# A change to a kernel

A Trainium2 kernel in raw Bass. Each change is traced through the code before it is run; then its result is given, and at the end why.

## The inputs

The reference program's inputs, by name, type and shape:

~~~text
x: float32 [16, 128, 256]
ctx_2048: float32 [16, 128, 256]
g_xattn: float32 [2]
g_ffn: float32 [2]
L0_xattn_time_decay: float32 [256]
L0_xattn_time_first: float32 [256]
L0_ffn_W_q: float32 [256, 128]
L0_ffn_keys: float32 [2, 64, 64]
L0_ffn_down_embed: float32 [512, 256]
L0_ffn_up_embed: float32 [512, 256]
L0_ffn_gate_w: float32 [256, 1024]
L0_ffn_up_w: float32 [256, 1024]
L0_ffn_down_w: float32 [1024, 256]
L1_xattn_Wq: float32 [256, 256]
L1_xattn_Wg: float32 [256, 256]
L1_xattn_bg: float32 [256]
L1_xattn_Wkv: float32 [512, 256]
L1_xattn_Wo: float32 [256, 256]
L1_ffn_expert_bias: float32 [8]
L1_ffn_gate_w: float32 [8, 256]
L1_ffn_w1: float32 [8, 128, 256]
L1_ffn_w2: float32 [8, 256, 128]
L1_ffn_w3: float32 [8, 128, 256]
L1_ffn_sw1: float32 [128, 256]
L1_ffn_sw2: float32 [256, 128]
L1_ffn_sw3: float32 [128, 256]
~~~

## The kernel

This version passes the check below. Parts that the changes do not touch are left out, as marked.

~~~python
from contextlib import ExitStack
import concourse.bass as bass
from concourse import mybir
ALU = mybir.AluOpType
ACT = mybir.ActivationFunctionType
F32 = mybir.dt.float32
F32R = mybir.dt.float32r
BF16 = mybir.dt.bfloat16
U32 = mybir.dt.uint32
AX_X = mybir.AxisListType.X
P = 128
NSEQ = 16
D = 256
C = D // P
GT = 4
GN = GT * P
NG = NSEQ // GT
NK = 64
TOPK = 8
NEXP = 512
EC = NEXP // P
HEADS = 16
HD = D // HEADS
HC = HEADS // C
KVW = P + HC
INTER = 1024
IC = INTER // P
NE = 8
LN_EPS = 1e-5
Z_EPS = 1e-6
U_LEAST = -60.0
LOWEST = -3.0e38
BANKS = 6
LATER = KVW + TOPK * TOPK + 2 * NE + TOPK + C * P + 4 * NK
PAD = P + 1
MAIN_FIRST = [0, 8, 4, 12]
MLP_UNITS = IC + EC
MOE_UNITS = 1 + NE
LAG = 2
RING = LAG + 1
SETUP_JOBS = 2 * C * 2 + C + 1
HOSTS = [("mlp", 0), ("mlp", 1), ("moe", 0), ("mlp", 2), ("mlp", 3), ("moe", 1), ("moe", 2), ("moe", 3)]
def host_units(kind):
    return MLP_UNITS if kind == "mlp" else MOE_UNITS
def steps(text):
    out = []
    for item in text.split(","):
        kind, g, *which = item.split()
        out += [(kind, int(g), int(part)) for part in which]
    return out
START = """wkv_in 0 0, wkv_in 1 0, wkv_in 0 1 2, wkv_in 1 1 2, kv 0 0, split 0 0 1,
# ... lines 52 to 56 left out
PLAN = {
# ... lines 58 to 81 left out
SCHED = steps(START)
for kind, f in HOSTS:
    for part in range(kind == "mlp", 1 + host_units(kind) + LAG):
        SCHED.append((kind, f, part))
        if part in PLAN[(kind, f)]:
            SCHED += steps(PLAN[(kind, f)][part])
APPLY = {"wkv_in": 1, "route_in": 1, "attn_in": 1, "moe_in": 1, "mlp_in": 0}
TRANSPOSE = {kind: part + 1 for kind, part in APPLY.items()}
XN_ORDER = {s[:2]: n for n, s in enumerate(s for s in SCHED if APPLY.get(s[0]) == s[2])}
SPLIT_ORDER = {s: n for n, s in enumerate(s for s in XN_ORDER if s[0] in ("mlp_in", "moe_in"))}
STATS_ORDER = {s[:2]: n for n, s in enumerate(s for s in SCHED if s[0] in APPLY and s[0] != "mlp_in" and s[2] == 0)}
FIRST_UNIT = {h: sum(host_units(k) for k, _ in HOSTS[:n]) for n, h in enumerate(HOSTS)}
ALL_UNITS = [(kind, f, u) for kind, f in HOSTS for u in range(host_units(kind))]
ROUTE_TURN = {s[1]: n for n, s in enumerate(s for s in SCHED if s[0] == "route" and s[2] == 2)}
TANHS = {s: n + 1 for n, s in enumerate(s for s in ALL_UNITS if s[0] == "mlp" or s[2] == 0)}
def prep_seqs(g):
    return [2 * g, 2 * g + 1, 2 * g + 8, 2 * g + 9]
def main_seqs(f):
    return [MAIN_FIRST[f] + t for t in range(GT)]
def build(nc, io):
    with ExitStack() as ctx:
        def sb(name, shape, dt=F32):
            return ctx.enter_context(nc.sbuf_tensor(name, shape, dt))
        def sem(name):
            return ctx.enter_context(nc.semaphore(name))
        ring = [ctx.enter_context(nc.psum_tensor(f"ring{k}", [P, GN], F32)) for k in range(BANKS)]
        acc = [ctx.enter_context(nc.psum_tensor(f"acc{k}", [P, 2, D], F32)) for k in range(2)]
        x_nat = sb("x_nat", [P, NSEQ, D])
        kv_sum = sb("kv_sum", [P, NSEQ, C * KVW])
        small = sb("small", [P, P + 2 * C + 4])
        ident = small[:, 0:P]
# ... lines 113 to 117 left out
        at = [0]
        def const(width):
            at[0] += width
            return later[:, at[0] - width:at[0]]
        head_mask = const(KVW)
        iota8 = const(TOPK * TOPK).rearrange("p (r c) -> p r c", r=TOPK)
        iota_e = const(NE)
        e_bias = const(NE)
        rank_f = const(TOPK)
        wq0 = const(C * P).rearrange("p (c m) -> p c m", c=C)
        keys_bd = const(4 * NK).rearrange("p (a m) -> p a m", a=2)
        key_iota = sb("key_iota", [P, NK, TOPK], BF16)
        rank_w = sb("rank_w", [P, TOPK], BF16)
        decay = sb("decay", [P, C, GT * PAD])
        ew = sb("ew", [P, C])
        bias_a = sb("bias_a", [P, C])
        bias_b = sb("bias_b", [P, C])
        minus_half = sb("minus_half", [P, GT])
        ones_row = sb("ones_row", [1, P])
        bg = sb("bg", [1, D])
        wkv = sb("wkv", [P, C, 2 * D])
        wo = sb("wo", [P, C, D])
        up_h = sb("up_h", [P, 2, C, INTER], F32R)
# ... lines 141 to 143 left out
        wqg = sb("wqg", [P, C, 2 * D])
# ... lines 145 to 148 left out
        sel_picks = sb("sel_picks", [TOPK + NK, EC, P], BF16)
        sel_exps = sb("sel_exps", [TOPK + NK + 1, EC + 2, P], F32R)
        picks_t = sb("picks_t", [TOPK + NK, GN], BF16)
        mean_rstd = sb("mean_rstd", [P, NSEQ, 2])
        rstd2 = sb("rstd2", [P, NSEQ])
        xn = [sb(f"xn{k}", [P, GT, D]) for k in range(2)]
        stats = sb("stats", [P, 2, GT, 6])
        mv = sb("mv", [P, 2, GT, 2])
        var_eps = sb("var_eps", [P, 2, GT])
        rstd = sb("rstd", [P, 2, GT])
        v_t = [sb(f"v_t{c}", [P, GN]) for c in range(C)]
        main_a = [sb(f"main_a{c}", [P, 2, GT * PAD]) for c in range(C)]
        main_b = [sb(f"main_b{c}", [P, 2, GN]) for c in range(C)]
        logits_of = [sb(f"logits{k}", [P, 2 * GT, NK]) for k in range(2)]
# ... lines 163 to 174 left out
        k_e = [sb(f"k_e{k}", [P, D]) for k in range(2)]
# ... lines 176 to 180 left out
        xt_f = xt_f_pad[:, 0:C * GN].rearrange("p (c n) -> p c n", c=C)
        act_s = [sb(f"act_s{k}", [P, GN]) for k in range(RING)]
        hid = [sb(f"hid{k}", [P, GN]) for k in range(RING)]
# ... lines 184 to 190 left out
        ee_a_of = [pads if g == 1 else main_a for g in range(NG)]
        ee_b_of = [[q_f, gate_s] if g == 1 else main_b for g in range(NG)]
        v_of = [[act_s[1], act_s[2]] if g == 1 else v_t for g in range(NG)]
        att = [sb(f"att{k}", [P, D]) for k in range(2)]
        z_den = sb("z_den", [P, HEADS])
        s_e = sb("s_e", [P, GT, NE])
        s_b = sb("s_b", [P, GT, NE])
        s_top = sb("s_top", [P, GT, TOPK])
        s_idx = sb("s_idx", [P, GT, TOPK], U32)
        s_if = sb("s_if", [P, GT, 2])
        s_m = sb("s_m", [P, GT, NE])
        stage = [sb(f"stage{k}", [P, 2 * D]) for k in range(2)]
        ws_h = [sb(f"ws_h{k}", [P, C, 2, P], F32R) for k in range(2)]
        ws_l = [sb(f"ws_l{k}", [P, C, 2, P], F32R) for k in range(2)]
        bank_full = [sem(f"bank_full{k}") for k in range(BANKS)]
# ... lines 206 to 209 left out
        attn_loaded = sem("attn_loaded")
        sel_loaded = sem("sel_loaded")
        ctx_loaded = [sem(f"ctx_loaded{g}") for g in range(NG)]
        out_stored = sem("out_stored")
        casts_ready = sem("casts_ready")
        pool_setup = sem("pool_setup")
        dve_setup = sem("dve_setup")
        act_setup = sem("act_setup")
        var_ready = sem("var_ready")
        rstd_ready = sem("rstd_ready")
        xn_ready = sem("xn_ready")
# ... lines 221 to 235 left out
        scores_ready = sem("scores_ready")
        qf_ready = sem("qf_ready")
        gated_ready = sem("gated_ready")
        wsplit_h = sem("wsplit_h")
        wsplit_l = sem("wsplit_l")
# ... lines 241 to 261 left out
        def moe_job(f, e):
            return SETUP_JOBS + f * MOE_UNITS + e
        place = {}
        last_xt_read = {}
        def full(eng, key):
            k, n = place[key]
            eng.wait_ge(bank_full[k], n)
            return ring[k]
        def freed(eng, key):
            k, n = place[key]
            eng.wait_ge(bank_free[k], n)
        def free_sem(key):
            return bank_free[place[key][0]]
        def unit_of(kind, f, u):
            return FIRST_UNIT[(kind, f)] + u
        def hidden(eng, n):
            kind, f, u = ALL_UNITS[n]
            if kind == "mlp" and u >= IC:
                eng.wait_ge(peer_ready, EC * f + u - IC + 1)
            elif kind == "mlp" or u == 0:
                freed(eng, ((kind, f), "B", u))
            else:
                eng.wait_ge(expert_ready, NE * f + u)
        def xt_wait(eng, n):
            if n > 0:
                k, turn = place[last_xt_read[n - 1]]
                eng.wait_ge(bank_full[k], turn)
        def ws_wait(eng, j):
            if j >= SETUP_JOBS + 2:
                f, u = divmod(j - 2 - SETUP_JOBS, MOE_UNITS)
                full(eng, (("moe", f), "B", u))
            f, u = divmod(j - SETUP_JOBS, MOE_UNITS)
            if u < 2:
                before = [h for h in HOSTS[:HOSTS.index(("moe", f))] if h[0] == "mlp"][-1]
                full(eng, (before, "OVER"))
        exps_t_h = ws_h[0][0:TOPK + NK + 1, :, :, :].rearrange("p c w m -> p (c w m)")
        exps_t_l = ws_l[0][0:TOPK + NK + 1, :, :, :].rearrange("p c w m -> p (c w m)")
        key_iota_f = hid[0][:, :]
        sel_picks_f = hid[1][0:TOPK + NK, :]
        sel_exps_f = host_s[:, :, :].rearrange("p a b -> p (a b)")[0:TOPK + NK + 1, 0:(EC + 2) * P]
        block = ctx.enter_context(nc.Block())
        @block.tensor
        def _(pe):
            uses = [0]
            def open_bank(key):
                k, n = uses[0] % BANKS, uses[0] // BANKS + 1
                uses[0] += 1
                place[key] = (k, n)
                if n > 1:
                    pe.wait_ge(bank_free[k], n - 1)
                return ring[k]
            def close_bank(key, last):
                last.then_inc(bank_full[place[key][0]], 1)
            def transpose_xn(step):
                n = XN_ORDER[step]
                pe.wait_ge(xn_ready, n + 1)
                for c in range(C):
                    key = (step, "T", c)
                    bank = open_bank(key)
                    for t in range(GT):
                        last = pe.transpose(bank[:, t * P:(t + 1) * P], xn[n % 2][:, t, c * P:(c + 1) * P], ident)
                    close_bank(key, last)
            def three_pass(out, wh, wl, xh, xl, first, final):
                pe.matmul(out, wl, xh, start=first, stop=False, skip_group_check=True)
                pe.matmul(out, wh, xl, start=False, stop=False, skip_group_check=True)
                return pe.matmul(out, wh, xh, start=False, stop=final, skip_group_check=True)
            def up(step, name, u, wh, wl):
                key = (step, name, u)
                bank = open_bank(key)
                for c in range(C):
                    last = three_pass(bank[:, :], wh(c), wl(c), xt_h[:, c, :], xt_l[:, c, :], c == 0, c == C - 1)
                close_bank(key, last)
                return key
            def down(kind, f, u):
                n = unit_of(kind, f, u)
                if u == 0 and n > 0:
                    pe.wait_ge(acc_free, 2 * HOSTS.index((kind, f)))
                pe.wait_ge(down_loaded[n % RING], 16 * (n // RING + 1))
                hidden(pe, n)
                final = u == host_units(kind) - 1
                for t in range(GT):
                    last = pe.matmul(acc[t // 2][:, t % 2, :], hid[n % RING][:, t * P:(t + 1) * P], w_down[n % RING][:, :],
                                     start=u == 0 and t % 2 == 0, stop=final, skip_group_check=True)
                last.then_inc(down_done, 1)
            def spread(step, name, k):
                key = (step, name)
                bank = open_bank(key)
                pe.matmul(bank[:, :], sel_exps[:, k, :], exps_t_l, start=True, stop=False)
                last = pe.matmul(bank[:, :], sel_exps[:, k, :], exps_t_h, start=False, stop=True)
                close_bank(key, last)
            pe.wait_ge(small_loaded, 16)
            first_use = set()
            def once(name, sem, n):
                if name not in first_use:
                    first_use.add(name)
                    pe.wait_ge(sem, n)
            for kind, g, part in SCHED:
# ... lines 359 to 456 left out
                        down(kind, g, u - LAG)
                elif kind == "attn":
                    if part == 0:
                        once("attn", attn_loaded, 48)
                        for c in range(C):
                            freed(pe, (("attn_in", g), "T", c))
                    if part < 2:
# ... lines 464 to 470 left out
                    elif part < 4:
                        p = part - 2
                        key = (step, "G", p)
                        bank = open_bank(key)
                        for t in range(2):
                            o = bank[:, t * D:(t + 1) * D]
                            tok = slice((2 * p + t) * P, (2 * p + t + 1) * P)
                            pe.matmul(o, ones_row[:, :], bg[:, :], start=True, stop=False)
                            for k in range(C):
                                last = pe.matmul(o, xt_f[:, k, tok], wqg[:, k, D:], start=False, stop=(k == C - 1))
                        close_bank(key, last)
                    elif part < 8:
                        t = part - 4
# ... lines 484 to 527 left out
                elif kind == "moe":
                    u = part - 1
                    if u < MOE_UNITS:
                        j = moe_job(g, u)
                        pe.wait_ge(wsplit_l, j + 1)
                        n = (j - SETUP_JOBS) % 2
                        if u > 0:
                            pe.wait_ge(scores_ready, g + 1)
                            key = (step, "W", u)
                            bank = open_bank(key)
                            for t in range(GT):
                                lhs = s_e[:, t, u - 1:u].broadcast_to([P, P])
                                last = pe.transpose(bank[:, t * P:(t + 1) * P], lhs, ident)
                            close_bank(key, last)
                        for w, name in enumerate("AB"):
                            key = up(step, name, u, lambda c: ws_h[n][:, c, w, :], lambda c: ws_l[n][:, c, w, :])
                        if u == MOE_UNITS - 1:
                            last_xt_read[SPLIT_ORDER[("moe_in", g)]] = key
                    if u >= LAG:
                        down(kind, g, u - LAG)
        @block.scalar
        def _(act):
            def split_high(j):
                _, h, _, cols = jobs[j]
                act.wait_ge(stage_loaded[j % 2], 16 * (j // 2 + 1))
                if j >= SETUP_JOBS:
                    ws_wait(act, j)
                act.activation(h, stage[j % 2][:, 0:cols], ACT.Copy).then_inc(wsplit_h, 1)
            def score_rows(step, g, u):
                bank = full(act, (step, "W", u))
                if u > 2:
                    freed(act, (step, "B", u - 2))
                elif u == 1:
                    hidden(act, unit_of("moe", g, 0) - 1)
                act.activation(host_s[:, u % 2, :], bank[:, :], ACT.Copy).then_inc(free_sem((step, "W", u)), 1)
            def cast_consts():
                act.wait_ge(later_loaded, 16)
                act.wait_ge(sel_loaded, 48)
                act.activation(key_iota[:, :, :].rearrange("p a b -> p (a b)"), key_iota_f, ACT.Copy)
                act.activation(rank_w[:, :], rank_f, ACT.Copy)
                act.activation(identb[:, :], ident, ACT.Copy)
                act.activation(sel_picks[:, :, :].rearrange("k c p -> k (c p)"), sel_picks_f, ACT.Copy)
                act.activation(sel_exps[:, :, :].rearrange("k c p -> k (c p)"), sel_exps_f,
                               ACT.Copy).then_inc(casts_ready, 1)
            act.wait_ge(small_loaded, 16)
            act.activation(gates, gates, ACT.Tanh).then_inc(act_setup, 1)
            act.activation(ew[:, :], td, ACT.Exp).then_inc(act_link, 1)
            act.wait_ge(act_link, 1)
            act.activation(ew[:, :], ew[:, :], ACT.Exp, scale=-1.0).then_inc(act_setup, 1)
            act.wait_ge(dve_setup, 1)
            for kind, g, part in SCHED:
                step = (kind, g)
                ee_a, ee_b = ee_a_of[g], ee_b_of[g]
                if kind == "wkv_in" and part == 2:
                    if g > 1:
                        full(act, (("route", 0 if g == 2 else 2), "Q"))
                    for c in range(C):
# ... lines 585 to 588 left out
                                       bias=bias_a[:, c:c + 1]).then_inc(free_sem((step, "T", c)), 1)
# ... lines 590 to 607 left out
                        act.activation(ee_b[c][:, 1, :], bank[:, :], ACT.Copy).then_inc(free_sem((step, "T", c)), 1)
# ... lines 609 to 629 left out
                        act.activation(xt_f[:, c, :], bank[:, :], ACT.Copy).then_inc(free_sem((step, "T", c)), 1)
# ... lines 631 to 645 left out
                        act.activation(er_s[:, c, :], bank[:, :], ACT.Copy).then_inc(free_sem((step, "T", c)), 1)
# ... lines 647 to 649 left out
                                   scale=-1.0).then_inc(free_sem((step, "S")), 1)
# ... lines 651 to 659 left out
                elif kind in ("mlp", "moe") and 1 <= part <= host_units(kind):
# ... lines 661 to 664 left out
                    if kind == "mlp" or u == 0:
                        bank = full(act, (step, "A", u))
                        if n >= RING:
                            hidden(act, n - RING)
                        act.activation(act_s[n % RING][:, :], bank[:, :], ACT.Tanh, scale=0.5).then_inc(tanh_ready, 1)
                    if kind == "mlp" and u == IC:
                        bank = full(act, (step, "EY"))
                        act.activation(host_s[:, 0, :], bank[:, :], ACT.Copy).then_inc(free_sem((step, "EY")), 1)
                    if kind == "moe":
                        if u > 0:
                            score_rows(step, g, u)
                            freed(act, (step, "A", u))
                            act.wait_ge(down_done, n - RING + 1)
                            act.activation(hid[n % RING][:, :], act_s[n % RING][:, :], ACT.Tanh,
                                           scale=0.5).then_inc(expert_tanh, 1)
                        if u + 2 < MOE_UNITS:
                            split_high(moe_job(g, u + 2))
        @block.vector
        def _(dve):
            links = [0]
            def link(ins):
                links[0] += 1
                ins.then_inc(dve_link, 1)
                dve.wait_ge(dve_link, links[0])
            def free(key, ins):
                ins.then_inc(free_sem(key), 1)
                freed(dve, key)
            def moments(step, seqs):
                n = STATS_ORDER[step] % 2
                keep = step[0] == "route_in"
                for t, b in enumerate(seqs):
                    last = dve.bn_stats(stats[:, n, t, :], x_nat[:, b, :])
                link(last)
                for t, b in enumerate(seqs):
                    out = mean_rstd[:, b, :] if keep else mv[:, n, t, :]
                    last = dve.bn_aggr(out, stats[:, n, t, :])
                link(last)
                for p in range(2):
                    b = seqs[2 * p]
                    var = mean_rstd[:, b:b + 2, 1] if keep else mv[:, n, 2 * p:2 * p + 2, 1]
                    last = dve.tensor_scalar(var_eps[:, n, 2 * p:2 * p + 2], var, LN_EPS, None, ALU.add)
                last.then_inc(var_ready, 1)
            def normalize(step, seqs):
                n = XN_ORDER[step]
                if n >= 2:
                    prev = [s for s, k in XN_ORDER.items() if k == n - 2][0]
                    full(dve, (prev, "T", C - 1))
                if step in STATS_ORDER:
                    o = STATS_ORDER[step]
                    dve.wait_ge(rstd_ready, o + 1)
                if step[0] == "route_in":
                    for p in range(2):
                        b = seqs[2 * p]
                        last = dve.tensor_copy(rstd2[:, b:b + 2], rstd[:, o % 2, 2 * p:2 * p + 2])
                    link(last)
                for t, b in enumerate(seqs):
                    if step[0] in ("route_in", "mlp_in"):
                        m, r = mean_rstd[:, b, 0:1], rstd2[:, b:b + 1]
                    else:
                        m, r = mv[:, o % 2, t, 0:1], rstd[:, o % 2, t:t + 1]
                    last = dve.tensor_scalar(xn[n % 2][:, t, :], x_nat[:, b, :], m, r, ALU.subtract, ALU.mult)
                last.then_inc(xn_ready, 1)
            def residual(out, bank, gate):
                return dve.scalar_tensor_tensor(out, bank, gates[:, gate:gate + 1], out, ALU.mult, ALU.add)
            def scale_expert(step, g, u):
                n = unit_of("moe", g, u)
                if n >= RING:
                    hidden(dve, n - RING)
                freed(dve, (step, "W", u))
                bank = full(dve, (step, "A", u))
                dve.tensor_tensor(act_s[n % RING][:, :], bank[:, :], host_s[:, u % 2, :],
                                  ALU.mult).then_inc(free_sem((step, "A", u)), 1)
# ... lines 737 to 747 left out
            for kind, g, part in SCHED:
# ... lines 749 to 752 left out
                    if kind == "wkv_in":
                        dve.wait_ge(x_loaded[g], 32)
                    moments(step, seqs)
                elif APPLY.get(kind) == part:
                    normalize(step, seqs)
                elif kind == "wkv_out" and part < 6:
                    c, stage_of = divmod(part, 3)
                    half = GN // 2
# ... lines 761 to 863 left out
                                          ALU.subtract).then_inc(free_sem((step, "T", c)), 1)
# ... lines 865 to 869 left out
                elif kind == "mlp" and 1 <= part <= MLP_UNITS:
# ... lines 871 to 896 left out
                    else:
                        bank = full(dve, (step, "B", u))
                        if n >= RING:
                            dve.wait_ge(down_done, n - RING + 1)
                        elif n == 0:
                            dve.wait_ge(casts_ready, 1)
                        free((step, "B", u), dve.tensor_tensor(hid[n % RING][:, :], bank[:, :], s[:, :], ALU.mult))
                elif kind in ("mlp_out", "moe_out"):
                    host = HOSTS.index((kind[:3], g))
# ... lines 906 to 936 left out
                elif kind == "moe" and part == 0:
# ... lines 938 to 951 left out
                    link(dve.tensor_tensor(s_e[:, :, :], tab, s_if[:, :, 1:2].broadcast_to([P, GT, NE]),
                                           ALU.is_equal))
                    link(dve.tensor_tensor(s_m[:, :, :], s_m[:, :, :], s_e[:, :, :], ALU.add))
                    dve.tensor_tensor(s_e[:, :, :], s_m[:, :, :], s_b[:, :, :], ALU.mult).then_inc(scores_ready, 1)
                    dve.wait_ge(scores_ready, g + 1)
                elif kind == "moe" and part <= MOE_UNITS + 1:
                    u = part - 1
# ... lines 959 to 978 left out
        @block.gpsimd
        def _(pool):
            pool.memset(minus_half[:, :], -0.5)
            pool.memset(ones_row[:, :], 1.0)
            for k in range(2):
                pool.memset(v_x[k][:, :, P:], 1.0)
            for c in range(C):
                pool.memset(decay[:, c, :].rearrange("p (t j) -> p t j", t=GT)[:, :, 0:1], 0.0)
                for ee_a in (main_a, pads):
                    last = pool.memset(ee_a[c][:, :, :].rearrange("p s (t j) -> p s t j", t=GT)[:, :, :, 0:1], 0.0)
            last.then_inc(pool_setup, 1)
            pool.wait_ge(pool_setup, 1)
            for kind, g, part in SCHED:
                step = (kind, g)
                todo = []
                ee_a, ee_b, v = ee_a_of[g], ee_b_of[g], v_of[g]
                if step in STATS_ORDER and part == 0:
                    n = STATS_ORDER[step]
                    pool.wait_ge(var_ready, n + 1)
                    pool.tensor_tensor(rstd[:, n % 2, :], var_eps[:, n % 2, :], minus_half[:, :],
                                       ALU.pow).then_inc(rstd_ready, 1)
                elif kind == "wkv_in" and part == 2:
                    pool.wait_ge(ctx_loaded[g], 16 * C)
                    for c in range(C):
                        freed(pool, (step, "T", c))
                        pool.tensor_tensor(ee_b[c][:, 0, :], ee_b[c][:, 1, :], v[c][:, :], ALU.mult)
                        va = ee_a[c][:, :, :].rearrange("p s (t j) -> p s t j", t=GT)[:, :, :, 1:]
                        pool.tensor_tensor(va[:, 0], va[:, 1], v[c][:, :].rearrange("p (t j) -> p t j", t=GT),
                                           ALU.mult).then_inc(ev_ready, 1)
                elif kind == "wkv_out" and part in (2, 5):
                    c = part // 3
                    pool.wait_ge(recip_ready, C * g + c + 1)
                    pool.tensor_tensor(ee_b[c][:, 0, :], ee_b[c][:, 0, :], ee_b[c][:, 1, :],
                                       ALU.mult).then_inc(y_ready, 1)
                elif kind == "split":
                    todo = [part]
                elif kind == "weights":
                    todo = [moe_job(g, 0), moe_job(g, 1)]
                elif kind == "moe" and 1 <= part <= MOE_UNITS + 1:
                    u = part - 1
                    if u > 1:
                        n = unit_of(kind, g, u - 1)
                        freed(pool, (step, "B", u - 1))
                        pool.tensor_tensor(hid[n % RING][:, :], hid[n % RING][:, :], act_s[n % RING][:, :],
                                           ALU.mult).then_inc(expert_ready, 1)
                    if u + 2 < MOE_UNITS:
                        todo = [moe_job(g, u + 2)]
                for j in todo:
                    _, h, l, cols = jobs[j]
                    pool.wait_ge(wsplit_h, j + 1)
                    pool.tensor_tensor(l, stage[j % 2][:, 0:cols], h.bitcast(F32), ALU.subtract).then_inc(wsplit_l, 1)
        @block.sync
        def _(sp):
            def load_x(g):
                for p in range(2):
                    b = prep_seqs(g)[2 * p]
                    sp.dma_start(x_nat[:, b:b + 2, :],
                                 io["x"][b:b + 2].rearrange("b p d -> p b d")).then_inc(x_loaded[g], 16)
            def load_job(j):
                src, _, _, cols = jobs[j]
                if j >= 2:
                    sp.wait_ge(wsplit_l, j - 1)
                sp.dma_start(stage[j % 2][:, 0:cols], src).then_inc(stage_loaded[j % 2], 16)
            def load_down(n):
                if n >= len(ALL_UNITS):
                    return
                kind, f, u = ALL_UNITS[n]
                if n >= RING:
                    sp.wait_ge(down_done, n - RING + 1)
                sp.dma_start(w_down[n % RING][:, :], io["down_" + kind][u]).then_inc(down_loaded[n % RING], 16)
            def load_ctx(g):
                for c in range(C):
                    sp.dma_start(v_of[g][c][:, :], io["ctx_t"][g, :, c, :]).then_inc(ctx_loaded[g], 16)
# ... lines 1052 to 1054 left out
            load_ctx(0)
            sp.dma_start(wkv[:, :, :], io["wkv"]).then_inc(wkv_loaded, 16)
            load_ctx(1)
            load_job(0)
            load_job(1)
            sp.dma_start(later[:, :], io["later"]).then_inc(later_loaded, 16)
            for dst, name in ((key_iota_f, "key_iota"), (sel_picks_f, "sel_picks"), (sel_exps_f, "sel_exps")):
                sp.dma_start(dst, io[name]).then_inc(sel_loaded, 16)
            sp.dma_start(bg[:, :], io["bg"]).then_inc(attn_loaded, 16)
            stores = 0
            for kind, g, part in SCHED:
                step = (kind, g)
# ... lines 1067 to 1097 left out
def kernel(**inputs):
# ... lines 1099 to 1102 left out
    def chunked(w):
        return np.ascontiguousarray(w.reshape(-1, P, w.shape[-1]).transpose(1, 0, 2))
    def everywhere(v):
        return np.ascontiguousarray(np.broadcast_to(v, (P,) + v.shape))
# ... lines 1107 to 1120 left out
    sel_picks = np.zeros((TOPK + NK, EC, P), f32)
    sel_exps = np.zeros((TOPK + NK + 1, EC + 2, P), f32)
# ... lines 1123 to 1125 left out
            sel_picks[TOPK + p % NK, c, p] = 1
        sel_exps[TOPK + p % NK, EC, p] = 1
    sel_exps[TOPK + NK, EC + 1, P - 1] = 1
    arrays = {
        "x": a["x"],
        "ctx_t": ctx_g,
        "small": np.concatenate([
            np.eye(P, dtype=f32), a["L0_xattn_time_decay"].reshape(C, P).T, a["L0_xattn_time_first"].reshape(C, P).T,
            everywhere(np.stack([a["g_xattn"], a["g_ffn"]], 1).reshape(-1))], 1),
        "later": np.concatenate([
            mask.astype(f32), everywhere(np.repeat(np.arange(TOPK, dtype=f32), TOPK)),
            everywhere(np.arange(NE, dtype=f32)), everywhere(a["L1_ffn_expert_bias"]),
            everywhere(TOPK - np.arange(TOPK, dtype=f32)), chunked(a["L0_ffn_W_q"]).reshape(P, -1),
            keys_bd.reshape(P, -1)], 1),
        "key_iota": everywhere(np.repeat(np.arange(NK, dtype=f32), TOPK)),
        "sel_picks": sel_picks.reshape(TOPK + NK, -1),
        "sel_exps": sel_exps.reshape(TOPK + NK + 1, -1),
        "bg": a["L1_xattn_bg"][None],
        "wkv": chunked(a["L1_xattn_Wkv"].T),
        "wo": chunked(a["L1_xattn_Wo"].T),
        "down_mlp": np.concatenate([a["L0_ffn_down_w"], a["L0_ffn_up_embed"]]).reshape(MLP_UNITS, P, D),
# ... lines 1147 to 1155 left out
    io, feeds = {}, {}
    for name, v in arrays.items():
        v = np.ascontiguousarray(v)
        feeds[f"in_{name}"] = v
        io[name] = nc.dram_tensor(f"in_{name}", v.shape, mybir.dt.from_np(v.dtype), kind="ExternalInput").ap()
    io["out"] = nc.dram_tensor("out_x", (NSEQ, P, D), F32, kind="ExternalOutput").ap()
# ... lines 1162 to 1165 left out
~~~

## The check

Each version is built for the chip and then run in the instruction-level simulator with its race detector on. The run must end, and the outputs must be finite and agree with the reference within bounds. A version can fail by a data race, a semaphore race, a deadlock, NaN or inf, wrong values, a read of memory that it has not written, or a refusal by the build. The simulator fills memory that was never written with NaN and refuses most reads of bytes that still belong to an earlier tile.

## Change 1, to the kernel above

~~~diff
--- before.py
+++ after.py
@@ -31,7 +31,8 @@
 U_LEAST = -60.0
 LOWEST = -3.0e38
 BANKS = 6
-LATER = KVW + TOPK * TOPK + 2 * NE + TOPK + C * P + 4 * NK
+LATER = KVW + TOPK * TOPK + 3 * NE + TOPK + C * P + 4 * NK
+BG_ROW = 32
 PAD = P + 1
 MAIN_FIRST = [0, 8, 4, 12]
 MLP_UNITS = IC + EC
@@ -124,6 +125,7 @@
         iota_e = const(NE)
         e_bias = const(NE)
         rank_f = const(TOPK)
+        row_sel_f = const(NE)
         wq0 = const(C * P).rearrange("p (c m) -> p c m", c=C)
         keys_bd = const(4 * NK).rearrange("p (a m) -> p a m", a=2)
         key_iota = sb("key_iota", [P, NK, TOPK], BF16)
@@ -133,8 +135,6 @@
         bias_a = sb("bias_a", [P, C])
         bias_b = sb("bias_b", [P, C])
         minus_half = sb("minus_half", [P, GT])
-        ones_row = sb("ones_row", [1, P])
-        bg = sb("bg", [1, D])
         wkv = sb("wkv", [P, C, 2 * D])
         wo = sb("wo", [P, C, D])
         up_h = sb("up_h", [P, 2, C, INTER], F32R)
@@ -149,13 +149,15 @@
         sel_picks = sb("sel_picks", [TOPK + NK, EC, P], BF16)
         sel_exps = sb("sel_exps", [TOPK + NK + 1, EC + 2, P], F32R)
         picks_t = sb("picks_t", [TOPK + NK, GN], BF16)
-        mean_rstd = sb("mean_rstd", [P, NSEQ, 2])
         rstd2 = sb("rstd2", [P, NSEQ])
+        shift2 = sb("shift2", [P, NSEQ])
         xn = [sb(f"xn{k}", [P, GT, D]) for k in range(2)]
         stats = sb("stats", [P, 2, GT, 6])
         mv = sb("mv", [P, 2, GT, 2])
         var_eps = sb("var_eps", [P, 2, GT])
+        neg_mean = sb("neg_mean", [P, 2, GT])
         rstd = sb("rstd", [P, 2, GT])
+        shift = sb("shift", [P, 2, GT])
         v_t = [sb(f"v_t{c}", [P, GN]) for c in range(C)]
         main_a = [sb(f"main_a{c}", [P, 2, GT * PAD]) for c in range(C)]
         main_b = [sb(f"main_b{c}", [P, 2, GN]) for c in range(C)]
@@ -191,7 +193,7 @@
         ee_a_of = [pads if g == 1 else main_a for g in range(NG)]
         ee_b_of = [[q_f, gate_s] if g == 1 else main_b for g in range(NG)]
         v_of = [[act_s[1], act_s[2]] if g == 1 else v_t for g in range(NG)]
-        att = [sb(f"att{k}", [P, D]) for k in range(2)]
+        att = k_e
         z_den = sb("z_den", [P, HEADS])
         s_e = sb("s_e", [P, GT, NE])
         s_b = sb("s_b", [P, GT, NE])
@@ -199,6 +201,14 @@
         s_idx = sb("s_idx", [P, GT, TOPK], U32)
         s_if = sb("s_if", [P, GT, 2])
         s_m = sb("s_m", [P, GT, NE])
+        s_split = sb("s_split", [P, GT, 2 * NE], F32R)
+        row_data = sb("row_data", [BG_ROW + 1, GN], F32R)
+        score_t = row_data[0:2 * NE, :]
+        bg_h = row_data[BG_ROW:, 0:D].unsqueeze(1)
+        bg_l = row_data[BG_ROW:, D:].unsqueeze(1)
+        row_sel = sb("row_sel", [BG_ROW + 1, NE], F32R)
+        sel_score = row_sel[0:2 * NE, :]
+        one = row_sel[BG_ROW:, 0:1]
         stage = [sb(f"stage{k}", [P, 2 * D]) for k in range(2)]
         ws_h = [sb(f"ws_h{k}", [P, C, 2, P], F32R) for k in range(2)]
         ws_l = [sb(f"ws_l{k}", [P, C, 2, P], F32R) for k in range(2)]
@@ -212,6 +222,8 @@
         ctx_loaded = [sem(f"ctx_loaded{g}") for g in range(NG)]
         out_stored = sem("out_stored")
         casts_ready = sem("casts_ready")
+        bg_ready = sem("bg_ready")
+        pool_link = sem("pool_link")
         pool_setup = sem("pool_setup")
         dve_setup = sem("dve_setup")
         act_setup = sem("act_setup")
@@ -297,6 +309,7 @@
         exps_t_h = ws_h[0][0:TOPK + NK + 1, :, :, :].rearrange("p c w m -> p (c w m)")
         exps_t_l = ws_l[0][0:TOPK + NK + 1, :, :, :].rearrange("p c w m -> p (c w m)")
         key_iota_f = hid[0][:, :]
+        bg_f = hid[2][BG_ROW:BG_ROW + 1, 0:D].unsqueeze(1)
         sel_picks_f = hid[1][0:TOPK + NK, :]
         sel_exps_f = host_s[:, :, :].rearrange("p a b -> p (a b)")[0:TOPK + NK + 1, 0:(EC + 2) * P]
         block = ctx.enter_context(nc.Block())
@@ -349,6 +362,11 @@
                 pe.matmul(bank[:, :], sel_exps[:, k, :], exps_t_l, start=True, stop=False)
                 last = pe.matmul(bank[:, :], sel_exps[:, k, :], exps_t_h, start=False, stop=True)
                 close_bank(key, last)
+            def weigh(step, u):
+                key = (step, "W", u)
+                bank = open_bank(key)
+                lhs = sel_score[:, u - 1:u].broadcast_to([2 * NE, P])
+                close_bank(key, pe.matmul(bank[:, :], lhs, score_t, start=True, stop=True))
             pe.wait_ge(small_loaded, 16)
             first_use = set()
             def once(name, sem, n):
@@ -457,7 +475,7 @@
                         down(kind, g, u - LAG)
                 elif kind == "attn":
                     if part == 0:
-                        once("attn", attn_loaded, 48)
+                        once("attn", attn_loaded, 32)
                         for c in range(C):
                             freed(pe, (("attn_in", g), "T", c))
                     if part < 2:
@@ -472,12 +490,16 @@
                         p = part - 2
                         key = (step, "G", p)
                         bank = open_bank(key)
+                        once("bg", bg_ready, 1)
+                        both = bank[:, :].rearrange("p (t d) -> p t d", t=2)
+                        for n, bias in enumerate((bg_l, bg_h)):
+                            pe.matmul(both, one.broadcast_to([1, P]), bias.broadcast_to([1, 2, D]), start=n == 0,
+                                      stop=False, skip_group_check=True)
                         for t in range(2):
-                            o = bank[:, t * D:(t + 1) * D]
                             tok = slice((2 * p + t) * P, (2 * p + t + 1) * P)
-                            pe.matmul(o, ones_row[:, :], bg[:, :], start=True, stop=False)
                             for k in range(C):
-                                last = pe.matmul(o, xt_f[:, k, tok], wqg[:, k, D:], start=False, stop=(k == C - 1))
+                                last = pe.matmul(bank[:, t * D:(t + 1) * D], xt_f[:, k, tok], wqg[:, k, D:], start=False,
+                                                 stop=(k == C - 1), skip_group_check=True)
                         close_bank(key, last)
                     elif part < 8:
                         t = part - 4
@@ -531,16 +553,21 @@
                         j = moe_job(g, u)
                         pe.wait_ge(wsplit_l, j + 1)
                         n = (j - SETUP_JOBS) % 2
-                        if u > 0:
-                            pe.wait_ge(scores_ready, g + 1)
-                            key = (step, "W", u)
-                            bank = open_bank(key)
-                            for t in range(GT):
-                                lhs = s_e[:, t, u - 1:u].broadcast_to([P, P])
-                                last = pe.transpose(bank[:, t * P:(t + 1) * P], lhs, ident)
-                            close_bank(key, last)
+                        if u > 1:
+                            weigh(step, u)
                         for w, name in enumerate("AB"):
                             key = up(step, name, u, lambda c: ws_h[n][:, c, w, :], lambda c: ws_l[n][:, c, w, :])
+                            if u == 1 and w == 0:
+                                pe.wait_ge(scores_ready, g + 1)
+                                st = (step, "ST")
+                                bank = open_bank(st)
+                                for t in range(GT):
+                                    last = pe.transpose(bank[0:2 * NE, t * P:(t + 1) * P], s_split[:, t, :].bitcast(F32),
+                                                        ident)
+                                close_bank(st, last)
+                        if u == 1:
+                            freed(pe, (step, "ST"))
+                            weigh(step, u)
                         if u == MOE_UNITS - 1:
                             last_xt_read[SPLIT_ORDER[("moe_in", g)]] = key
                     if u >= LAG:
@@ -553,6 +580,21 @@
                 if j >= SETUP_JOBS:
                     ws_wait(act, j)
                 act.activation(h, stage[j % 2][:, 0:cols], ACT.Copy).then_inc(wsplit_h, 1)
+            def normalize(step, seqs):
+                n = XN_ORDER[step]
+                if n >= 2:
+                    prev = [s for s, k in XN_ORDER.items() if k == n - 2][0]
+                    full(act, (prev, "T", C - 1))
+                if step in STATS_ORDER:
+                    o = STATS_ORDER[step]
+                    act.wait_ge(rstd_ready, o + 1)
+                for t, b in enumerate(seqs):
+                    if step[0] in ("route_in", "mlp_in"):
+                        r, m = rstd2[:, b:b + 1], shift2[:, b:b + 1]
+                    else:
+                        r, m = rstd[:, o % 2, t:t + 1], shift[:, o % 2, t:t + 1]
+                    last = act.activation(xn[n % 2][:, t, :], x_nat[:, b, :], ACT.Identity, bias=m, scale=r)
+                last.then_inc(xn_ready, 1)
             def score_rows(step, g, u):
                 bank = full(act, (step, "W", u))
                 if u > 2:
@@ -562,9 +604,11 @@
                 act.activation(host_s[:, u % 2, :], bank[:, :], ACT.Copy).then_inc(free_sem((step, "W", u)), 1)
             def cast_consts():
                 act.wait_ge(later_loaded, 16)
-                act.wait_ge(sel_loaded, 48)
+                act.wait_ge(sel_loaded, 64)
                 act.activation(key_iota[:, :, :].rearrange("p a b -> p (a b)"), key_iota_f, ACT.Copy)
                 act.activation(rank_w[:, :], rank_f, ACT.Copy)
+                act.activation(row_sel[:, :], row_sel_f[0:BG_ROW + 1, :], ACT.Copy)
+                act.activation(bg_h, bg_f, ACT.Copy)
                 act.activation(identb[:, :], ident, ACT.Copy)
                 act.activation(sel_picks[:, :, :].rearrange("k c p -> k (c p)"), sel_picks_f, ACT.Copy)
                 act.activation(sel_exps[:, :, :].rearrange("k c p -> k (c p)"), sel_exps_f,
@@ -578,7 +622,9 @@
             for kind, g, part in SCHED:
                 step = (kind, g)
                 ee_a, ee_b = ee_a_of[g], ee_b_of[g]
-                if kind == "wkv_in" and part == 2:
+                if APPLY.get(kind) == part:
+                    normalize(step, main_seqs(g) if kind in ("mlp_in", "attn_in", "moe_in") else prep_seqs(g))
+                elif kind == "wkv_in" and part == 2:
                     if g > 1:
                         full(act, (("route", 0 if g == 2 else 2), "Q"))
                     for c in range(C):
@@ -671,6 +717,9 @@
                         bank = full(act, (step, "EY"))
                         act.activation(host_s[:, 0, :], bank[:, :], ACT.Copy).then_inc(free_sem((step, "EY")), 1)
                     if kind == "moe":
+                        if u == 1:
+                            bank = full(act, (step, "ST"))
+                            act.activation(score_t, bank[0:2 * NE, :], ACT.Copy).then_inc(free_sem((step, "ST")), 1)
                         if u > 0:
                             score_rows(step, g, u)
                             freed(act, (step, "A", u))
@@ -690,40 +739,18 @@
                 ins.then_inc(free_sem(key), 1)
                 freed(dve, key)
             def moments(step, seqs):
-                n = STATS_ORDER[step] % 2
-                keep = step[0] == "route_in"
+                n = STATS_ORDER[step]
+                k = n % 2
                 for t, b in enumerate(seqs):
-                    last = dve.bn_stats(stats[:, n, t, :], x_nat[:, b, :])
+                    last = dve.bn_stats(stats[:, k, t, :], x_nat[:, b, :])
                 link(last)
                 for t, b in enumerate(seqs):
-                    out = mean_rstd[:, b, :] if keep else mv[:, n, t, :]
-                    last = dve.bn_aggr(out, stats[:, n, t, :])
+                    last = dve.bn_aggr(mv[:, k, t, :], stats[:, k, t, :])
                 link(last)
-                for p in range(2):
-                    b = seqs[2 * p]
-                    var = mean_rstd[:, b:b + 2, 1] if keep else mv[:, n, 2 * p:2 * p + 2, 1]
-                    last = dve.tensor_scalar(var_eps[:, n, 2 * p:2 * p + 2], var, LN_EPS, None, ALU.add)
-                last.then_inc(var_ready, 1)
-            def normalize(step, seqs):
-                n = XN_ORDER[step]
                 if n >= 2:
-                    prev = [s for s, k in XN_ORDER.items() if k == n - 2][0]
-                    full(dve, (prev, "T", C - 1))
-                if step in STATS_ORDER:
-                    o = STATS_ORDER[step]
-                    dve.wait_ge(rstd_ready, o + 1)
-                if step[0] == "route_in":
-                    for p in range(2):
-                        b = seqs[2 * p]
-                        last = dve.tensor_copy(rstd2[:, b:b + 2], rstd[:, o % 2, 2 * p:2 * p + 2])
-                    link(last)
-                for t, b in enumerate(seqs):
-                    if step[0] in ("route_in", "mlp_in"):
-                        m, r = mean_rstd[:, b, 0:1], rstd2[:, b:b + 1]
-                    else:
-                        m, r = mv[:, o % 2, t, 0:1], rstd[:, o % 2, t:t + 1]
-                    last = dve.tensor_scalar(xn[n % 2][:, t, :], x_nat[:, b, :], m, r, ALU.subtract, ALU.mult)
-                last.then_inc(xn_ready, 1)
+                    dve.wait_ge(rstd_ready, n - 1)
+                dve.tensor_scalar(neg_mean[:, k, :], mv[:, k, :, 0], -1.0, None, ALU.mult)
+                dve.tensor_scalar(var_eps[:, k, :], mv[:, k, :, 1], LN_EPS, None, ALU.add).then_inc(var_ready, 1)
             def residual(out, bank, gate):
                 return dve.scalar_tensor_tensor(out, bank, gates[:, gate:gate + 1], out, ALU.mult, ALU.add)
             def scale_expert(step, g, u):
@@ -753,8 +780,6 @@
                     if kind == "wkv_in":
                         dve.wait_ge(x_loaded[g], 32)
                     moments(step, seqs)
-                elif APPLY.get(kind) == part:
-                    normalize(step, seqs)
                 elif kind == "wkv_out" and part < 6:
                     c, stage_of = divmod(part, 3)
                     half = GN // 2
@@ -899,7 +924,7 @@
                         if n >= RING:
                             dve.wait_ge(down_done, n - RING + 1)
                         elif n == 0:
-                            dve.wait_ge(casts_ready, 1)
+                            dve.wait_ge(bg_ready, 1)
                         free((step, "B", u), dve.tensor_tensor(hid[n % RING][:, :], bank[:, :], s[:, :], ALU.mult))
                 elif kind in ("mlp_out", "moe_out"):
                     host = HOSTS.index((kind[:3], g))
@@ -952,7 +977,10 @@
                     link(dve.tensor_tensor(s_e[:, :, :], tab, s_if[:, :, 1:2].broadcast_to([P, GT, NE]),
                                            ALU.is_equal))
                     link(dve.tensor_tensor(s_m[:, :, :], s_m[:, :, :], s_e[:, :, :], ALU.add))
-                    dve.tensor_tensor(s_e[:, :, :], s_m[:, :, :], s_b[:, :, :], ALU.mult).then_inc(scores_ready, 1)
+                    link(dve.tensor_tensor(s_e[:, :, :], s_m[:, :, :], s_b[:, :, :], ALU.mult))
+                    link(dve.tensor_copy(s_split[:, :, 0:NE], s_e[:, :, :]))
+                    dve.tensor_tensor(s_split[:, :, NE:], s_e[:, :, :], s_split[:, :, 0:NE].bitcast(F32),
+                                      ALU.subtract).then_inc(scores_ready, 1)
                     dve.wait_ge(scores_ready, g + 1)
                 elif kind == "moe" and part <= MOE_UNITS + 1:
                     u = part - 1
@@ -979,7 +1007,6 @@
         @block.gpsimd
         def _(pool):
             pool.memset(minus_half[:, :], -0.5)
-            pool.memset(ones_row[:, :], 1.0)
             for k in range(2):
                 pool.memset(v_x[k][:, :, P:], 1.0)
             for c in range(C):
@@ -994,9 +1021,22 @@
                 ee_a, ee_b, v = ee_a_of[g], ee_b_of[g], v_of[g]
                 if step in STATS_ORDER and part == 0:
                     n = STATS_ORDER[step]
+                    k = n % 2
                     pool.wait_ge(var_ready, n + 1)
-                    pool.tensor_tensor(rstd[:, n % 2, :], var_eps[:, n % 2, :], minus_half[:, :],
-                                       ALU.pow).then_inc(rstd_ready, 1)
+                    if n >= 2:
+                        prev = [s for s, m in STATS_ORDER.items() if m == n - 2][0]
+                        pool.wait_ge(xn_ready, XN_ORDER[prev] + 1)
+                    pool.tensor_tensor(rstd[:, k, :], var_eps[:, k, :], minus_half[:, :],
+                                       ALU.pow).then_inc(pool_link, 1)
+                    pool.wait_ge(pool_link, n + 1)
+                    if kind == "route_in":
+                        for p in range(2):
+                            b, s = prep_seqs(g)[2 * p], slice(2 * p, 2 * p + 2)
+                            pool.tensor_copy(rstd2[:, b:b + 2], rstd[:, k, s])
+                            last = pool.tensor_tensor(shift2[:, b:b + 2], neg_mean[:, k, s], rstd[:, k, s], ALU.mult)
+                    else:
+                        last = pool.tensor_tensor(shift[:, k, :], neg_mean[:, k, :], rstd[:, k, :], ALU.mult)
+                    last.then_inc(rstd_ready, 1)
                 elif kind == "wkv_in" and part == 2:
                     pool.wait_ge(ctx_loaded[g], 16 * C)
                     for c in range(C):
@@ -1012,6 +1052,9 @@
                                        ALU.mult).then_inc(y_ready, 1)
                 elif kind == "split":
                     todo = [part]
+                    if part == 7:
+                        pool.wait_ge(casts_ready, 1)
+                        pool.tensor_tensor(bg_l, bg_f, bg_h.bitcast(F32), ALU.subtract).then_inc(bg_ready, 1)
                 elif kind == "weights":
                     todo = [moe_job(g, 0), moe_job(g, 1)]
                 elif kind == "moe" and 1 <= part <= MOE_UNITS + 1:
@@ -1058,9 +1101,9 @@
             load_job(0)
             load_job(1)
             sp.dma_start(later[:, :], io["later"]).then_inc(later_loaded, 16)
-            for dst, name in ((key_iota_f, "key_iota"), (sel_picks_f, "sel_picks"), (sel_exps_f, "sel_exps")):
+            for dst, name in ((key_iota_f, "key_iota"), (sel_picks_f, "sel_picks"), (sel_exps_f, "sel_exps"),
+                              (bg_f, "bg")):
                 sp.dma_start(dst, io[name]).then_inc(sel_loaded, 16)
-            sp.dma_start(bg[:, :], io["bg"]).then_inc(attn_loaded, 16)
             stores = 0
             for kind, g, part in SCHED:
                 step = (kind, g)
@@ -1126,6 +1169,10 @@
             sel_picks[TOPK + p % NK, c, p] = 1
         sel_exps[TOPK + p % NK, EC, p] = 1
     sel_exps[TOPK + NK, EC + 1, P - 1] = 1
+    score_rows = np.zeros((P, NE), f32)
+    for p in range(2 * NE):
+        score_rows[p, p % NE] = 1
+    score_rows[BG_ROW] = 1
     arrays = {
         "x": a["x"],
         "ctx_t": ctx_g,
@@ -1135,12 +1182,12 @@
         "later": np.concatenate([
             mask.astype(f32), everywhere(np.repeat(np.arange(TOPK, dtype=f32), TOPK)),
             everywhere(np.arange(NE, dtype=f32)), everywhere(a["L1_ffn_expert_bias"]),
-            everywhere(TOPK - np.arange(TOPK, dtype=f32)), chunked(a["L0_ffn_W_q"]).reshape(P, -1),
+            everywhere(TOPK - np.arange(TOPK, dtype=f32)), score_rows, chunked(a["L0_ffn_W_q"]).reshape(P, -1),
             keys_bd.reshape(P, -1)], 1),
         "key_iota": everywhere(np.repeat(np.arange(NK, dtype=f32), TOPK)),
         "sel_picks": sel_picks.reshape(TOPK + NK, -1),
         "sel_exps": sel_exps.reshape(TOPK + NK + 1, -1),
-        "bg": a["L1_xattn_bg"][None],
+        "bg": a["L1_xattn_bg"][None, None],
         "wkv": chunked(a["L1_xattn_Wkv"].T),
         "wo": chunked(a["L1_xattn_Wo"].T),
         "down_mlp": np.concatenate([a["L0_ffn_down_w"], a["L0_ffn_up_embed"]]).reshape(MLP_UNITS, P, D),
~~~

### Trace

1. Hunks in order.
- `LATER` grows by `NE`; `BG_ROW = 32`; new const `row_sel_f`.
- `ones_row`, `bg`, `mean_rstd` go; `shift2`, `neg_mean`, `shift` come.
- `att = k_e` (alias).
- New F32R tiles `s_split`, `row_data` [33, 512] (views `score_t` rows 0..15, `bg_h`, `bg_l` row 32), `row_sel` [33, 8].
- Semaphores `bg_ready`, `pool_link`; `bg_f` is row 32 of `hid[2]`.
- PE: `weigh`; `attn_loaded` 48 to 32; bias matmuls of bank "G"; new bank "ST".
- ACT: gains `normalize`; `sel_loaded` 48 to 64; two casts; copy of "ST" into `score_t`.
- DVE: `moments` rewritten, `normalize` removed; n == 0 waits `bg_ready`; `s_split` written.
- Pool: `rstd`, `shift`, `rstd2`, `shift2`; `bg_l` at split part 7.
- SP and host: `bg` loads on `sel_loaded`; `score_rows` joins `later`.

2. Counts. `const` widths: KVW, 64, NE, NE, TOPK, NE, C*P, 4*NK. That is 3*NE, matching `LATER`, and the host puts `score_rows` after `rank_f` in the same order. Four DMAs on `sel_loaded` give 64, and the wait is for the full 64. One of three increments leaves `attn_loaded`: 32. These agree.

3. Space. Per partition, added: `row_data` 2048 B, `s_split` 256, `row_sel` 32, `later` 32, `shift2` 64, `shift` and `neg_mean` 64, total 2496. Removed: `att` 2048, `bg` 1024, `ones_row` 512, `mean_rstd` 128, total 3712. SBUF use shrinks. PSUM is unchanged.

4. `bg_f` lives in `hid[2]`. Readers: ACT's `bg_h` copy, before the instruction carrying `casts_ready`; Pool's subtract after `pool.wait_ge(casts_ready, 1)`. Who overwrites `hid[2]` first? DVE at unit n = 2, after `dve.wait_ge(bg_ready, 1)` at n = 0 on the same queue. `bg_ready` follows `casts_ready`, so `hid[0]` and `hid[1]` keep their old protection too. The Pool operands all sit on partition 32. Whether ("split", g, 7) occurs exactly once, and after `cast_consts`, is in the schedule text left out; `SETUP_JOBS` = 8 + 2 + 1 = 11, so job 7 exists.

5. Bank "G". First matmul: `start=n == 0`, output `both` covers 512 columns, K = 1, both operands on partition 32, M = 128. The Trainium skill, "PSUM — Partial Sum Buffer", states that a first matmul clears the written bits of the whole bank and sets those it writes. All 512 columns are then set, so `bg_h` and the four later matmuls accumulate. Is there a row-tile clash? The K = 1 matmuls use row tile 32 and the following K = 128 matmuls use the full array on the same bank. The earlier code mixed a K = 1 matmul at row 0 with them. The skill's warning concerns different row tiles of one tiling mode, and these differ in mode; this stays a small refusal or conflict risk. `one` is written before `casts_ready`, which `bg_ready` covers through `once("bg", bg_ready, 1)`.

6. Banks "ST" and "W", u = 1. PE opens A1, ST, B1, then waits `freed(pe, (step, "ST"))`, then opens W1. ACT copies ST, then waits W1 in `score_rows`, then `freed(act, A1)`. DVE `scale_expert` waits W1 freed, then frees A1. Can `open_bank` for W1 wait on something behind it? It needs the bank used six opens earlier: counting back from W1 past B1, ST, A1, B0 and A0, that is the bank of S, whose release does not wait on W1. ACT's ST wait sits after the tanh of unit 0, which needs A0 and, through `hidden(act, n - RING)`, an earlier unit, but not W1. No cycle is visible.
Overwrite of `score_t` for host g+1: the ST transposes follow the last `weigh` of host g on PE, matmuls complete in program order, and ACT waits `full(ST)`. Overwrite of `s_split`: DVE's earlier `freed(dve, W, u)` follows ST of the previous host. Values: row p of `score_t` is hi for p < 8 and lo for 8..15; `score_rows[p, p % NE] = 1` sums both for expert u-1. Only rows 0..15 of the bank are written and read.

7. Stats chain, n = 0, 1, 2. DVE writes `neg_mean[k]` and `var_eps[k]` after `link(last)`; at n = 2 it waits `rstd_ready >= 1`, Pool's last read of slot 0. Pool at n = 2 waits `xn_ready >= XN_ORDER[prev] + 1` before overwriting `rstd[0]`, which ACT read. `pool_link` takes one increment per n and is waited at n + 1, ordering the pow before its readers. `mv[k]` is rewritten at n + 2 after the links of n + 1, which follow its reads. `neg_mean` precedes the `var_ready` instruction on DVE, as `rstd2` precedes the `rstd_ready` instruction on Pool. Arithmetic: x*r + (-mean*r) is the same normalisation; `scale` and `bias` as [P,1] pointers are legal.

8. `rstd2`/`shift2` for "mlp_in". ACT makes no `rstd_ready` wait there. `main_seqs(0)` = 0..3 needs route_in 0 and 1. ACT's own route_in `normalize` waited `rstd_ready`, and DVE formerly wrote `rstd2` at that same schedule point, so these steps come earlier in `SCHED`. Closed.

9. Waits that left with DVE's `normalize`: the `full(prev "T")` wait and `rstd_ready`, both rebuilt on ACT, and the link after the `rstd2` copy, which Pool now makes before `rstd_ready`. The read of `x_nat` also moved engines. Is it ordered after DVE's residual writes? For steps in `STATS_ORDER`: DVE `moments` reads the same sequences after the residual, then `var_ready`, `rstd_ready`, ACT. For "mlp_in": `x_nat` was last written before route_in stats of those sequences, since those stats must describe it, and ACT waited on them. Is the read ordered before later DVE writes? The "wkv_out" and "*_out" residuals take banks computed from the transposes of that `xn`, which wait `xn_ready`. For route_in, the next write is mlp_out, downstream of the mlp_in `xn_ready`, later on ACT's queue. Initial load: `dve.wait_ge(x_loaded[g], 32)` leads through the chain.

10. Deadlock from the move? ACT now blocks at `rstd_ready` and `full(prev "T")` at schedule point s; both come from steps earlier in the common `SCHED`. Pool's new `xn_ready` wait at stats n needs the apply step of n-2 to be earlier. Slot n % 2 of `mv` in the old code already forced that order, except for route_in, whose `rstd` slot forced it. DVE's wait needs only Pool's step n-2. DVE loses knowledge it gained from those waits; any use of it is in lines left out.

11. `att = k_e`. Every line that writes or reads `att` and `k_e` ("kv" and "attn" parts on ACT, DVE, PE) is left out. Whether the last PE read of `k_e` is ordered before the first `att` write cannot be shown. `kv_sum` is produced from `k_e` and consumed by attention, but "kv" and "attn" steps of different groups may interleave in `PLAN`. Both names index one tensor [P, D], so shapes agree.

12. Weighing. No printed line leads to a failure. The open risks are the `att`/`k_e` alias, orderings DVE lost in unseen code, and builder acceptance of the float32r broadcast matmuls. The riskiest printed access is Pool's overwrite of `rstd` and `shift` under ACT's reads, closed by `pool.wait_ge(xn_ready, XN_ORDER[prev] + 1)`. The forecast is a pass, with a data race as the likeliest alternative.

Verdict before the run: it passes the check (chance of passing: 55 in 100).

### Result

The version failed with a data race.

~~~text
RaceCondition: Serialization hazard (Pool instruction with Q7 core 2 reading SBUF partitions 32-47 then Pool instruction with Q7 core 0 reading SBUF partitions 32-47): the earlier instruction is Pool instruction #47 and engine Pool is only synchronized with Pool instructions through #46 when the current instruction issues; two Q7 cores both reading, or both writing, the same 16 SBUF partitions at the same time can corrupt data and hang the Pool engine (seen on trn2 hardware). Make the Pool engine wait for the earlier instruction's completion before it issues the current one.
Earlier instruction:
I-5654 :  PL TensorTensor wait:S[wsplit_h]>=7 out=[dt.float32r@up_l_set+2560:[[4096, 128], [1, 512]]] in=[dt.float32@stage0_set:[[512, 128], [1, 512]], dt.float32@up_h_set+2560:[[4096, 128], [1, 512]]] op=AluOpType.subtract  update:S[wsplit_l]++1
Current instruction:
I-5656 :  PL TensorTensor wait:S[casts_ready]>=1 out=[dt.float32r@row_data_set+16640:[[512, 1], [1, 256]]] in=[dt.float32@hid2_set+16384:[[512, 1], [1, 256]], dt.float32@row_data_set+16384:[[512, 1], [1, 256]]] op=AluOpType.subtract  update:S[bg_ready]++1
~~~

## Trying a fix

The earlier instruction, I-5654, is split job 6: it waits `wsplit_h` >= 7 and spans 128 partitions, so Q7 core 2 serves partitions 32-47. The current one, I-5656, is the change's `bg_l` subtract at `part == 7`. Its operands start at partition 32 (`BG_ROW`), and cores count from that start, so core 0 reads partitions 32-47. `pool.wait_ge(casts_ready, 1)` orders ACT's casts, not Pool instruction #47, hence synchronization only through #46. A repair can make Pool wait for job 6: seven completions, `wsplit_l` >= `part`. The same slip follows: job 7's subtract spans 128 partitions and comes right after, so this repair makes Pool also wait for `bg_ready`. Other printed Pool compute instructions span all partitions. Starting the row at partition 0 instead would overlap `score_t`.

~~~diff
--- before.py
+++ after.py
@@ -1055,5 +1055,7 @@
                     if part == 7:
                         pool.wait_ge(casts_ready, 1)
+                        pool.wait_ge(wsplit_l, part)
                         pool.tensor_tensor(bg_l, bg_f, bg_h.bitcast(F32), ALU.subtract).then_inc(bg_ready, 1)
+                        pool.wait_ge(bg_ready, 1)
                 elif kind == "weights":
                     todo = [moe_job(g, 0), moe_job(g, 1)]
~~~

Jobs 0 to 6 give `wsplit_l` seven increments before job 7, so the first wait is met and orders I-5654 before the subtract. The second orders the subtract before job 7. Both counts come from earlier Pool instructions, so no cycle forms, and no space is added. A fault hidden so far may show: the `att = k_e` alias rests on left-out lines, as do orderings that DVE lost with `normalize`. A pass is somewhat likelier than not. Chance of passing: 66 in 100.

The patched version passed the check.

The run confirms that the two waits together clear the hazard and hide no second fault in the check; the patched version was not run on a chip. The patch cures the fault and keeps the change whole. It gives up the overlap of the row subtract with jobs 6 and 7. No run tested either wait alone. "Other printed Pool compute instructions span all partitions" is likely only: the shapes of `v_x` and `pads` and the operands listed in `jobs` are left out.

## Why change 1 failed

The rule comes from the message: when two Q7 cores both read, or both write, the same 16 partitions, their instructions need a completion wait between them, even when they share no bytes. In the passing kernel the job subtracts follow instructions whose printed operands start at partition 0, so each core keeps its partitions.

The message says this can corrupt data and hang the Pool engine, as seen on trn2 hardware. The Trainium skill, "GPSIMD Engine Reference", says consecutive Pool instructions are no barrier between cores.

The trace in hindsight. Step 4 went wrong. It wrote "The Pool operands all sit on partition 32", which is true, and treated that as closing the matter. It checked who reads and overwrites `hid[2]`, but never looked at the Pool instructions issued just before and after the new subtract, and it showed no wait that orders them.

The printed code shows `wsplit_l` never waited on by Pool. It also shows the only printed Pool instruction whose operands do not start at partition 0. That called for a listed risk, although the assignment to core 0 and the read-read rule are printed only in the message.

Step 12's "No printed line leads to a failure" was false for the same reason: the printed Pool lines do. It ranked the `rstd`/`shift` overwrite as riskiest and omitted this instruction. The `att = k_e` alias and the mixed row tiles of step 5 remain in the patched version, which passes. The counts of steps 2 and 3 (64, 32, 2496, 3712) recount correctly.

To carry over. When a change brings together Pool compute instructions whose operands start at different partitions, count the cores of each from its own start. Where two different cores would both read, or both write, the same 16 partitions, check that Pool waits for the earlier instruction's completion before it issues the later one, even when no bytes are shared.
